# A change to a kernel

A Trainium2 kernel in raw Bass. Each change is traced through the code before it is run; then its result is given, and at the end why.

## The inputs

The reference program's inputs, by name, type and shape:

~~~text
x: float32 [32, 56, 128]
ctx_1024: float32 [32, 1500, 128]
L0_attn_w_qkv: float32 [128, 384]
L0_attn_proj_matrix: float32 [16, 8, 32]
L0_attn_w_out: float32 [128, 128]
L0_attn_b_out: float32 [128]
L0_xattn_Wq: float32 [128, 128]
L0_xattn_bq: float32 [128]
L0_xattn_Wk: float32 [128, 128]
L0_xattn_bk: float32 [128]
L0_xattn_Wv: float32 [128, 128]
L0_xattn_bv: float32 [128]
L0_xattn_Wo: float32 [128, 128]
L0_xattn_bo: float32 [128]
L0_ffn_W1: float32 [128, 512]
L0_ffn_b1: float32 [512]
L0_ffn_quantum_phases: float32 [512]
L0_ffn_quantum_weights_real: float32 [512]
L0_ffn_quantum_weights_imag: float32 [512]
L0_ffn_W2: float32 [512, 128]
L0_ffn_b2: float32 [128]
~~~

## The kernel

This version passes the check below. Parts that the changes do not touch are left out, as marked.

~~~python
from contextlib import ExitStack
import numpy as np
import concourse.bass as bass
from concourse import mybir
F32 = mybir.dt.float32
F16 = mybir.dt.float16
ALU = mybir.AluOpType
ACT = mybir.ActivationFunctionType
AX = mybir.AxisListType
P = 128
B, N, D = 32, 56, 128
S = 1500
# ... lines 13 to 16 left out
QUADS = B // 8
# ... lines 18 to 20 left out
HQ = H * N
KP = 125
KT = S // KP
KC = 3
CH = S // KC
MB = HQ // P
NM = MB * KC
# ... lines 28 to 30 left out
RING = 3
# ... lines 32 to 42 left out
for _name, _w in (("ident", P), ("wqT", P), ("wkT", P), ("wv", P), ("proj", H * FEAT), ("w_out", P),
# ... lines 44 to 46 left out
                  ("bk", 1), ("bv", 1), ("b1", 4), ("theta", 4), ("wr", 4), ("wi", 4)):
# ... lines 48 to 51 left out
def wait_past(engine, semaphore, count):
    if not isinstance(count, int) or count > 0:
        engine.wait_ge(semaphore, count)
def settle(engine, counter):
    engine.nop().then_inc(counter, 1)
STORE_ORDER = (0, 1, 3, 2)
END_SLOT = 2
X2T_STEPS = (2, 4, 6)
FBUF = 4
# ... lines 61 to 90 stand in the diff
    order = [("K", c) for c in range(KC)] + [("V", c) for c in range(KC)] + [("M", j) for j in range(NM)]
    return 2 + (order + [("X", 0)]).index((kind, i)) % 4
# ... lines 93 to 95 left out
        def w(name):
            at, width = PACK[name]
            return pack[:, at:at + width]
# ... lines 99 to 111 left out
def ln_stats(dve, src, stats, mv, sems, q):
    stats_done, var_ready, settled = sems
    for p in range(4):
        last = dve.bn_stats(stats[:, p, :], src[:, p * D:(p + 1) * D])
    last.then_inc(stats_done, 1)
    dve.wait_ge(stats_done, q + 1)
    settle(dve, settled)
    for p in range(4):
        last = dve.bn_aggr(mv[:, p, :], stats[:, p, :])
    last.then_inc(var_ready, 1)
def ln_apply(dve, src, dst, mv, std, rstd, std_ready, rstd_ready, q):
# ... lines 123 to 125 left out
    for p in range(4):
        last = dve.tensor_scalar(dst[:, p * D:(p + 1) * D], src[:, p * D:(p + 1) * D],
                                 mv[:, p, 0:1], rstd[:, p:p + 1], ALU.subtract, ALU.mult)
    return last
def decoder_block(nc, ctx_dram, x_dram, pack_dram, out_dram, m):
    pack, w, ident, eps, b2_all, wslots = (m[k] for k in ("pack", "w", "ident", "eps", "b2_all", "wslots"))
# ... lines 132 to 138 stand in the diff
        def sem(name):
            return stack.enter_context(nc.semaphore(name))
        wqp, wkp = sb("wqp", [P, H * FEAT]), sb("wkp", [P, H * FEAT])
        WkH, WkL = sb("WkH", [P, P], F16), sb("WkL", [P, P], F16)
        WvH, WvL = sb("WvH", [P, P], F16), sb("WvL", [P, P], F16)
# ... lines 144 to 161 left out
        qh = sb("qh", [P, B * SLOT], F16)
        ql = sb("ql", [P, B * SLOT], F16)
        q_stack = sb("q_stack", [96, G, B * SLOT], F16)
# ... lines 165 to 184 left out
        sp_settled, pool_settled, dve_settled = sem("sp_settled"), sem("pool_settled"), sem("dve_settled")
        mask_kv = w("maskKV").rearrange("p (e a c) -> p e a c", e=1, a=1).to_broadcast([P, 2, 8, 32])
# ... lines 187 to 193 stand in the diff
        v_ext = [sb(f"v_ext{i}", [P, KT, G, 48]) for i in range(2)]
        probs = sb("probs", [P, PBUF, HQ])
        mx = sb("mx", [P, NM])
        mrow = sb("mrow", [P, MB])
        m16, mT = sb("m16", [P, MB], F16), sb("mT", [MB, P], F16)
        ident16 = sb("ident16", [P, P], F16)
# ... lines 200 to 203 left out
        ready = {k: sem(f"unit_{k}") for k in "KVMXRY"}
        kh_done, kl_done, v_done, mx_done = sem("kh_done"), sem("kl_done"), sem("v_done"), sem("mx_done")
        m_fold, m_cast, m_ready, m_placed = sem("m_fold"), sem("m_cast"), sem("m_ready"), sem("m_placed")
        qd_ready, qm_ready, k_stacked = sem("qd_ready"), sem("qm_ready"), sem("k_stacked")
        s_ready, p_ready, pv_done = sem("s_ready"), sem("p_ready"), sem("pv_done")
        o_copied, r_inv, o_ready, y_added = sem("o_copied"), sem("r_inv"), sem("o_ready"), sem("y_added")
# ... lines 210 to 220 left out
        ln_stats_done, ln_var, ln_std, ln_rstd = ([sem(f"ln{k}_{what}") for k in (2, 3)]
# ... lines 222 to 228 left out
        UNITS = QUADS * G
        LAST = QUADS - 1
# ... lines 231 to 242 stand in the diff
                sp.dma_start(pack[:, 0:PACK_FIRST], pack_dram[:, 0:PACK_FIRST]).then_inc(pack_first, 16)
                sp.wait_ge(x_zeroed, 1)
                for e in range(2):
                    sp.dma_start(x_pairs[SLOT * e:SLOT * e + N, 0:4, :], x_view[e, :, 0:4, :]
                                 ).then_inc(x_first, 16)
                sp.dma_start(pack[:, PACK_FIRST:], pack_dram[:, PACK_FIRST:]).then_inc(pack_rest, 16)
                for e in range(2):
                    sp.dma_start(x_pairs[SLOT * e:SLOT * e + N, 4:, :], x_view[e, :, 4:, :]
                                 ).then_inc(x_rest, 16)
                def load(n, buf):
                    src = ctx_dram[bass.ds(n, 1), :, :].rearrange("o d s -> d (o s)")
                    sp.dma_start(c_in[:, buf, :], src).then_inc(c_loaded[buf], 16)
                load(0, 0)
                load(1, 1)
                def stack_q(q):
                    sp.wait_ge(ql_done, q + 1)
                    settle(sp, sp_settled)
                    wait_past(sp, q_stacked, q * 192)
                    if not isinstance(q, int):
                        settle(sp, sp_settled)
                    for c, part in enumerate((qh, ql, qh)):
                        for g in range(G):
                            sp.dma_start(q_stack[32 * c:32 * c + 32, g, bass.ds(q * QT, QT)],
                                         part[32 * g:32 * g + 32, bass.ds(q * QT, QT)]).then_inc(q_stacked, 16)
                stack_q(0)
                with sp.Fori(1, QUADS - 1) as q:
                    stack_q(q)
# ... lines 270 to 276 stand in the diff
                def place_m(n, u):
                    sp.wait_ge(m_ready, n + 1)
                    settle(sp, sp_settled)
                    sp.dma_start(q_diag[u][96:97, :].rearrange("o (r c) -> o r c", c=P), mT[:, :]).then_inc(m_placed, 16)
                sp.wait_ge(init, INIT)
                stack_k(0, 0)
                load(2, 0)
                sp.wait_ge(c_split, 2)
# ... lines 285 to 287 left out
                def body(b, u, stage2, load4):
                    if load4:
                        sp.wait_ge(c_split, b + 3)
                        settle(sp, sp_settled)
                        load(b + 4, u)
                    if stage2:
                        wait_past(sp, s_ready, b * KT)
                        settle(sp, sp_settled)
                        stack_k(b + 1, 1 - u)
                        place_m(b + 1, 1 - u)
                for b in range(2):
                    body(b, b, True, True)
                with sp.Fori(1, (B - 4) // 2) as i:
                    for u in range(2):
                        body(i * 2 + u, u, True, True)
                for b in range(B - 4, B):
                    body(b, b % 2, b + 1 < B, b + 4 < B)
                for count, q in enumerate(STORE_ORDER):
                    sp.wait_ge(out_ready, count + 1)
                    for e in range(2):
                        sp.dma_start(out_view[q, e, :, :, :],
                                     x_all[SLOT * e:SLOT * e + N, q, :].rearrange("r (p d) -> r p d", p=4)
                                     ).then_inc(stored, 16)
                sp.wait_ge(stored, QUADS * 32)
            @block.gpsimd
            def _(pool):
# ... lines 314 to 328 left out
                def add_b_out(q):
# ... lines 330 to 334 left out
                    nc.gpsimd.tensor_tensor(
                        xres[:, :].rearrange("p (a d) -> p a d", a=4), x_quad(q).rearrange("p (a d) -> p a d", a=4),
                        b_all[:, :].rearrange("p (o d) -> p o d", o=1).to_broadcast([P, 4, D]),
                        ALU.add).then_inc(xres_ready, 1)
# ... lines 339 to 344 left out
                def split(n, buf, half):
                    pool.wait_ge(c_loaded[buf], half * 16 + 16)
                    settle(pool, pool_settled)
                    nc.gpsimd.tensor_copy(c_hl[:, buf, 0, 0:S], c_in[:, buf, :]).then_inc(c_hi, 1)
                    pool.wait_ge(c_hi, n + 1)
                    nc.gpsimd.tensor_tensor(c_hl[:, buf, 1, 0:S], c_in[:, buf, :], c_hl[:, buf, 0, 0:S],
                                            ALU.subtract).then_inc(c_split, 1)
# ... lines 352 to 382 left out
                pool.wait_ge(ready["V"], KC)
                split(2, 0, 1)
                pool.wait_ge(q_stacked, 192 * QUADS)
                def body(b, pair, u, s1, s2, s3):
                    if s2:
                        wait_past(pool, s_ready, b * KT)
                        settle(pool, pool_settled)
                        diag_q(b + 1, 1 - u)
                    if s1:
                        pool.wait_ge(ready["M"], (b + 1) * NM)
                        settle(pool, pool_settled)
                        max_q(b + 2, u)
                    if s3:
                        pool.wait_ge(ready["V"], b * KC + 2 * KC)
                        split(b + 3, 1 - u, pair + 1 + u)
# ... lines 398 to 404 left out
                def add_b2(q):
                    pool.wait_ge(x2T_ps, q + 1)
                    xs = x_all[:, q, :].rearrange("p (a d) -> p a d", a=4)
                    nc.gpsimd.tensor_tensor(xs, xs, b2_all[:, :].rearrange("p (o d) -> p o d", o=1
                                                                           ).to_broadcast([P, 4, D]),
                                            ALU.add).then_inc(x2b_done, 1)
                for q in range(LAST):
                    add_b2(q)
                for k in range(UNITS):
                    pool.wait_ge(whole_ready, k + 1)
                    nc.gpsimd.tensor_tensor(turns[:, k % FBUF, :], turns[:, k % FBUF, :], whole[:, k % FBUF, :],
                                            ALU.subtract).then_inc(frac_ready, 1)
                add_b2(LAST)
            @block.scalar
            def _(act):
# ... lines 420 to 447 left out
                def denominators(q):
                    act.wait_ge(at_ps, q + 1)
                    nc.scalar.activation(den[:, :], banks[7], ACT.Identity, bias=eps_z[:, 0:1]).then_inc(den_done, 1)
# ... lines 451 to 456 left out
                def q_hi(q):
                    act.wait_ge(q_ps, q + 1)
                    nc.scalar.activation(qh[:, bass.ds(q * QT, QT)], banks[1], ACT.Identity,
                                         bias=w("bq")).then_inc(qh_done, 1)
                def exp(b, t):
                    act.wait_ge(s_ready, b * KT + t + 1)
                    wait_past(act, pv_done, b * KT + t - PBUF + 1)
                    nc.scalar.activation(probs[0:KP, t % PBUF, :].rearrange("p (a c) -> p a c", a=2),
                                         scores[t % 2][0:KP, :, 0:2 * GC], ACT.Exp, scale=SCALE).then_inc(p_ready, 1)
                def v_copy(n, i, u, bank):
                    act.wait_ge(ready["V"], n * 3 + i + 1)
                    nc.scalar.copy(v_ext[u][0:KP, 4 * i:4 * i + 4, :, 8:40],
                                   bank[0:KP, :].rearrange("p (t j c) -> p t j c", t=4, j=G)).then_inc(v_done, 1)
                def m_copy(n, bank):
# ... lines 471 to 482 stand in the diff
                with act.Fori(1, QUADS - 1) as q:
                    front(q, True, True)
# ... lines 485 to 494 stand in the diff
                act.wait_ge(turns_in, 1)
                nc.scalar.activation(ang[:, 3:5, :], ang[:, 1:3, :], ACT.Sin, scale=TWO_PI_BELOW).then_inc(sin_done, 1)
                root(QUADS - 1)
                x1_T(QUADS - 1)
# ... lines 499 to 519 stand in the diff
                                         bias=eps[:, 0:1]).then_inc(ln_std[k], 1)
                def x2_T(q):
# ... lines 522 to 528 stand in the diff
                body(B - 2, 0, False, True)
                root_f(0, 0, 4 * LAST, 1)
                body(B - 1, 1, False, False)
                def turn(k):
                    act.wait_ge(h_ps, k + 1)
                    nc.scalar.activation(turns[:, k % FBUF, :], banks[k % G], ACT.Identity,
# ... lines 535 to 537 left out
                for k in range(UNITS):
# ... lines 539 to 544 left out
                    if k == ROOT_UNIT:
                        root_f(0, 4 * LAST, 4 * QUADS, 2)
                    if k == ROOT_UNIT + 2:
                        x2_T(LAST)
                root_f(1, 0, 4 * LAST, LAST)
                root_f(1, 4 * LAST, 4 * QUADS, QUADS)
            @block.tensor
            def _(pe):
                pe.wait_ge(pack_first, 16)
                for i, name in enumerate(("wqT", "wkT")):
# ... lines 555 to 643 left out
                def unit(kind, i, n, u, bank, before):
                    if before is not None:
                        held, j, k = before
                        pe.wait_ge(DONE[held], k * PER[held] + j + 1)
                    if kind == "K":
                        if i == 0:
                            pe.wait_ge(c_split, n + 1)
                        for k, (wt, part) in enumerate(((WkH, 0), (WkH, 1), (WkL, 0))):
                            last = nc.tensor.matmul(bank[:, 0:CH], wt[:, :], c_hl[:, u, part, i * CH:(i + 1) * CH],
                                                    start=(k == 0), stop=(k == 2))
                    elif kind == "V":
                        for j in range(4):
                            at = (4 * i + j) * KP
# ... lines 657 to 669 stand in the diff
                    elif kind == "R":
                        pe.wait_ge(o_copied, n + 1)
                        nc.tensor.matmul(bank[:, 0:3 * N], w("selA"), o_sb[:, u, 0:3 * N], start=True, stop=True)
                        last = nc.tensor.matmul(bank[:, 3 * N:GC], w("selB"), o_sb[:, u, 3 * N:GC], start=True,
                                                stop=True)
                    else:
                        pe.wait_ge(o_ready, n * 2 + 2)
# ... lines 677 to 683 stand in the diff
                        pe.wait_ge(qd_ready, b + 1)
                        pe.wait_ge(m_placed, (b + 1) * 16)
                    wait_past(pe, p_ready, b * KT + t - 1)
# ... lines 687 to 691 left out
                def pv(b, t, u):
                    if t == 0:
                        pe.wait_ge(v_done, b * 3 + 3)
                        wait_past(pe, o_copied, b)
                    pe.wait_ge(p_ready, b * KT + t + 1)
                    for j in range(G):
                        at = j * GC
                        nc.tensor.matmul(O[32 * j:32 * j + 32, 0:3 * N], v_ext[u][0:KP, t, j, 0:32],
                                         probs[0:KP, t % PBUF, at:at + 3 * N], start=(t == 0), stop=(t == KT - 1),
                                         skip_group_check=True)
                    for j in range(G):
                        at = j * GC
                        last = nc.tensor.matmul(O[32 * j:32 * j + 16, 3 * N:GC], v_ext[u][0:KP, t, j, 32:48],
# ... lines 705 to 737 stand in the diff
                    for p in range(4):
                        last = nc.tensor.transpose(X2T_BANK[:, p * P:(p + 1) * P], x_all[:, q, p * D:(p + 1) * D],
                                                   ident)
                    last.then_inc(x2T_ps, 1)
                def hidden(k):
                    q, g = divmod(k, G)
# ... lines 744 to 748 left out
                def project(k):
                    q, g = divmod(k, G)
# ... lines 751 to 757 left out
                    if g == G - 1:
                        last.then_inc(f_ps, 1)
# ... lines 760 to 767 stand in the diff
                pe.wait_ge(pack_rest, 16)
                pe.wait_ge(split_done, 2)
# ... lines 770 to 772 left out
                early("K", 0, [0])
                queries(QUADS - 2)
                early("K", 0, range(1, KC))
                early("V", 0, range(KC))
                early("M", 0, range(0, 4))
                attend(QUADS - 1)
                early("M", 0, range(4, 8))
                out_projection(QUADS - 1)
                early("M", 0, range(8, 16))
                x1_T(QUADS - 1)
                early("M", 0, range(16, 19))
                queries(QUADS - 1)
                early("M", 0, range(19, NM))
                early("X", 0, [0])
                early("K1", 1, range(KC))
# ... lines 788 to 800 stand in the diff
                        unit("R", 0, B - 1, 1, ring[END_SLOT], None)
                        unit("Y", 0, B // 2 - 1, 0, ring[END_SLOT], None)
                    if k == ROOT_UNIT + 5:
                        x2_T(LAST)
# ... lines 805 to 809 left out
            def _(dve):
# ... lines 811 to 819 left out
                dve.memset(c_hl[:, :, :, S:S + 4], 0.0).then_inc(c_zeroed, 1)
                def feature(q, u):
# ... lines 822 to 827 left out
                    dve.scalar_tensor_tensor(dst, e_buf[:, u % 4, :], 1.0, relu_buf[:, u % 4, :], ALU.min,
                                             ALU.add).then_inc(feat_done, 1)
                def residual(q):
                    dve.wait_ge(yo_ps, q + 1)
                    dve.wait_ge(xres_ready, q + 1)
                    dve.tensor_tensor(xr[:, :], banks[1], xres[:, :], ALU.add).then_inc(xr_done, 1)
# ... lines 834 to 846 left out
                def q_lo(q):
                    dve.wait_ge(qh_done, q + 1)
                    dve.scalar_tensor_tensor(ql[:, bass.ds(q * QT, QT)], banks[1], w("bq"),
                                             qh[:, bass.ds(q * QT, QT)], ALU.add, ALU.subtract).then_inc(ql_done, 1)
# ... lines 851 to 877 left out
                for name, hi, lo in (("WkT", WkH, WkL), ("WvT", WvH, WvL)):
                    dve.tensor_tensor(lo[:, :], w(name), hi[:, :], ALU.subtract).then_inc(split_done, 1)
                for t in k_stack:
                    dve.memset(t[0:96, :, S:S + 4], 0.0).then_inc(init, 1)
                dve.memset(o_n[:, :, :, :], 0.0).then_inc(init, 1)
                steps = [0]
                def chain(ins):
                    ins.then_inc(c_step, 1)
                    steps[0] += 1
                    dve.wait_ge(c_step, steps[0])
# ... lines 888 to 890 left out
                chain(dve.tensor_scalar(n, n, ROUND, -ROUND, ALU.add, ALU.add))
                chain(dve.scalar_tensor_tensor(theta_r[:, :], n, -C1, theta, ALU.mult, ALU.add))
                chain(dve.scalar_tensor_tensor(theta_r[:, :], n, -C2, theta_r[:, :], ALU.mult, ALU.add))
                chain(dve.scalar_tensor_tensor(theta_r[:, :], n, -C3, theta_r[:, :], ALU.mult, ALU.add))
                chain(dve.tensor_scalar(f0, theta_r[:, :], INV2PI, None, ALU.mult))
                chain(dve.scalar_tensor_tensor(u_bias[:, :], w("b1"), 0.1 * INV2PI, f0, ALU.mult, ALU.add))
                chain(dve.tensor_scalar(f0, f0, 0.5, -0.5, ALU.min, ALU.max))
                chain(dve.tensor_scalar(f1, f0, 0.25, None, ALU.add))
                chain(dve.tensor_scalar(n, f1, ROUND, -ROUND, ALU.add, ALU.add))
                dve.tensor_tensor(f1, f1, n, ALU.subtract).then_inc(turns_in, 1)
                front(1, True)
# ... lines 902 to 918 stand in the diff
                                      ALU.max).then_inc(m_fold, 1)
                    dve.wait_ge(m_fold, n + 1)
                    wait_past(dve, ready["X"], n)
                    dve.tensor_scalar(m16[:, 0:MB], mrow[:, :], -1.0 / SHIFT, None, ALU.mult).then_inc(m_cast, 1)
                def invert(b, u, bank):
                    dve.wait_ge(ready["R"], b + 1)
                    dve.reciprocal(r_sb[:, u, :], bank[:, 0:GC]).then_inc(r_inv, 1)
                def scale_o(b, u):
                    dve.wait_ge(r_inv, b + 1)
                    dve.tensor_tensor(o_n[:, :, u, 0:N], o_sb[:, u, :].rearrange("p (s n) -> p s n", s=4),
                                      r_sb[:, u, :].rearrange("p (s n) -> p s n", s=4), ALU.mult).then_inc(o_ready, 1)
                def add_y(pair, bank):
                    dve.wait_ge(ready["Y"], pair + 1)
                    xs = x_pairs[:, bass.ds(pair, 1), :].rearrange("p o d -> p (o d)")
                    dve.tensor_tensor(xs, bank[:, 0:D], xs, ALU.add).then_inc(y_added, 1)
                def o_copy(b, u):
# ... lines 935 to 944 stand in the diff
                    m_max(0, i, banks[early_bank("M", i)])
                    if i == 3:
# ... lines 947 to 950 left out
                    if i == 12:
                        normalise(QUADS - 1)
# ... lines 953 to 959 stand in the diff
                chain(dve.tensor_tensor(ang[:, 5, :], ang[:, 5, :], ang[:, 6, :], ALU.add))
                chain(dve.scalar_tensor_tensor(s_coef[:, :], ang[:, 5, :], 0.1, w("wi"), ALU.mult, ALU.mult))
                def stats_of(k, pairs):
                    for a in pairs:
                        last = dve.bn_stats(stats_f[:, a, :], x_pairs[:, a, :])
                    last.then_inc(ln_stats_done[k], 1)
                def variances(k, pairs, count):
                    dve.wait_ge(ln_stats_done[k], count)
                    for a in pairs:
                        last = dve.bn_aggr(mv_f[:, k, a, :], stats_f[:, a, :])
                    last.then_inc(ln_var[k], 1)
                def invert_std(k, pairs, count):
                    dve.wait_ge(ln_std[k], count)
                    dve.reciprocal(rstd_f[:, k, pairs[0]:pairs[-1] + 1], std_f[:, k, pairs[0]:pairs[-1] + 1]
                                   ).then_inc(ln_rstd[k], 1)
                    dve.wait_ge(ln_rstd[k], count)
                def normalised(k, q):
                    for a in range(4 * q, 4 * q + 4):
                        last = dve.tensor_scalar(x_pairs[:, a, :], x_pairs[:, a, :], mv_f[:, k, a, 0:1],
                                                 rstd_f[:, k, a:a + 1], ALU.subtract, ALU.mult)
# ... lines 980 to 1013 stand in the diff
                body(B - 1, B // 2 - 1, 1, False, False, True)
                def rounded(k):
                    dve.wait_ge(turns_ready, k + 1)
                    wait_past(dve, frac_ready, k - FBUF + 1)
                    dve.tensor_scalar(whole[:, k % FBUF, :], turns[:, k % FBUF, :], ROUND, -ROUND, ALU.add,
                                      ALU.add).then_inc(whole_ready, 1)
                def modulated(k):
                    dve.wait_ge(sine_ready, k + 1)
                    dve.scalar_tensor_tensor(z[:, k % FBUF, :], sine[:, k % FBUF, :], s_coef[:, k % G:k % G + 1],
                                             banks[k % G], ALU.mult, ALU.add).then_inc(z_ready, 1)
                def relu(k):
# ... lines 1025 to 1027 left out
                    dve.tensor_scalar(hid[k // G % 2][:, k % G, :], z[:, k % FBUF, :], w("b1")[:, k % G:k % G + 1], 0.0,
                                      ALU.add, ALU.max).then_inc(hid_ready, 1)
                def sum3(q):
                    dve.wait_ge(f_ps, q + 1)
                    dve.wait_ge(x2b_done, q + 1)
                    dve.tensor_tensor(x_all[:, q, :], F_BANKS[q % 2], x_all[:, q, :], ALU.add).then_inc(y_done, 1)
                    dve.wait_ge(y_done, q + 1)
                    pairs = range(4 * q, 4 * q + 4)
# ... lines 1036 to 1041 stand in the diff
                scale_o(B - 1, 1)
                for k in range(UNITS):
                    modulated(k)
# ... lines 1045 to 1047 left out
                    if k == 0:
                        add_y(last_pair, ring[END_SLOT])
                    if k == 1:
                        dve.wait_ge(y_added, last_pair + 1)
                        stats_of(0, last_quad)
                        variances(0, last_quad, 2)
                    if k == ROOT_UNIT:
                        invert_std(0, last_quad, 2)
                        normalised(0, LAST).then_inc(x2_done, 1)
                    if k >= G + 2 and k % G == 2:
                        sum3(k // G - 1)
                invert_std(1, early, 1)
                normalised(1, 0).then_inc(out_ready, 1)
                sum3(LAST)
                normalised(1, 1).then_inc(out_ready, 1)
                invert_std(1, last_quad, 2)
                normalised(1, LAST).then_inc(out_ready, 1)
                normalised(1, 2).then_inc(out_ready, 1)
def pack_inputs(i):
    t = {name: np.zeros((P, width), np.float32) for name, (_, width) in PACK.items()}
    f = {k: np.asarray(v) for k, v in i.items()}
    part = np.arange(P)
    t["ident"][part, part] = 1
# ... lines 1071 to 1077 left out
    for h in range(H):
        j, s = divmod(h, 4)
        at = 32 * j + (8 + 8 * s if s < 3 else 0)
        t["WoSlots"][at:at + HD, s * P:(s + 1) * P] = f["L0_xattn_Wo"].T[h * HD:(h + 1) * HD]
    t["selA"][32 * (part // 32), part] = 1
    t["selB"][32 * (part // 32) + 8, part] = 1
    for h in range(4):
        t["maskKV"][32 * h:32 * h + 32, 8 * h:8 * h + 8] = 1
    for h in range(4):
        t["maskQ"][part % 32 // HD == h, h] = 1
    for h in range(H):
        t["maskM"][part // HD == h, h] = 1
    t["W1"][:] = f["L0_ffn_W1"]
    t["W2"][:] = f["L0_ffn_W2"].reshape(4, P, D).transpose(1, 0, 2).reshape(P, 4 * D)
    for name, key in (("bq", "L0_xattn_bq"), ("bk", "L0_xattn_bk"), ("bv", "L0_xattn_bv")):
        t[name][:, 0] = f[key]
    for name, key in (("b1", "L0_ffn_b1"), ("theta", "L0_ffn_quantum_phases"),
                      ("wr", "L0_ffn_quantum_weights_real"), ("wi", "L0_ffn_quantum_weights_imag")):
        t[name][:] = f[key].reshape(4, P).T
    for n, key in enumerate(("L0_attn_b_out", "L0_xattn_bo", "L0_ffn_b2")):
        t["rows"][0, n * P:(n + 1) * P] = f[key]
    return np.ascontiguousarray(np.concatenate([t[name] for name in PACK], axis=1))
# ... lines 1100 to 1106 stand in the diff
    out = nc.dram_tensor("out", (B, N, D), F32, kind="ExternalOutput").ap()
    build(nc, *drams, out)
    return run_bass_kernel_spmd(nc, [arrays], core_ids=[0]).results[0]["out"]
~~~

## The check

Each version is built for the chip and then run in the instruction-level simulator with its race detector on. The run must end, and the outputs must be finite and agree with the reference within bounds. A version can fail by a data race, a semaphore race, a deadlock, NaN or inf, wrong values, a read of memory that it has not written, or a refusal by the build. The simulator fills memory that was never written with NaN and refuses most reads of bytes that still belong to an earlier tile.

## Change 1, to the kernel above

~~~diff
--- before.py
+++ after.py
@@ -61,30 +61,46 @@
 PROJECT_LAG = 5
 AHEAD = 2
 ROOT_UNIT = 4
-M_COUNTS = (2, 2, 3, 2, 3, 2, 3, 2, 2)
-V_STEPS, Y_STEP = (0, 2, 4), 6
-X_STEP = 11
-TAIL = [("K", c) for c in range(KC)]
-def unit_plan(u):
-    steps = [[] for _ in range(KT)]
-    m = 0
-    for t, count in enumerate(M_COUNTS, start=1):
-        for _ in range(count):
-            steps[t].append(("M", m))
-            m += 1
-    for i, t in enumerate(V_STEPS):
-        steps[t].append(("V", i))
-    steps[X_STEP].append(("X", 0))
-    steps[0].insert(0, ("R", 0))
-    if u == 0:
-        steps[Y_STEP].insert(0, ("Y", 0))
+EARLY_M = 14
+U1_SHIFT = 1
+M_ORDER = [(r, c) for c in range(KC) for r in range(MB)]
+PLAN = ((("M1", "M1"), ()), (("V",), ("M1",)), (("R", "M1"), ("K",)), (("M1",), ("V",)),
+        (("M1",), ("K",)), (("M1",), ("V",)), (("K",), ("M2",)), (("M2",), ("X", "M2")),
+        (("Y", "M2"), ("M2", "M2")), (("M2", "M2"), ("M2",)), (("M2",), ("M2",)), (("M2", "M2"), ("M2",)))
+FIRST_COUNTS = (3, 3, 3, 3, 2)
+def unit_plan(u, first=False):
+    made = {"M1": 0 if first else EARLY_M}
+    steps = []
+    for t, parts in enumerate(PLAN):
+        step = []
+        for part in range(2):
+            kinds = list(parts[part])
+            if first and part == 0 and t < len(FIRST_COUNTS):
+                kinds += ["M1"] * FIRST_COUNTS[t]
+            units = []
+            for kind in kinds:
+                if kind == "Y" and u:
+                    continue
+                units.append((kind, made.get(kind, 0)))
+                made[kind] = made.get(kind, 0) + 1
+            step.append(units)
+        steps.append(step)
+    assert made["M1"] == NM and made["M2"] == EARLY_M and made["V"] == made["K"] == KC
     return steps
+def active(kind, s1, s2, before):
+    return {"K": s1, "M2": s1, "R": before, "Y": before}.get(kind, s2)
 def ring_slots():
-    rounds = [[unit for step in unit_plan(u) for unit in step] + TAIL for u in range(2)]
-    first, second = len(rounds[0]), len(rounds[1])
-    skip = -(first + second) % RING
-    return [{unit: k % RING for k, unit in enumerate(rounds[0])},
-            {unit: (first + k + (skip if unit in TAIL else 0)) % RING for k, unit in enumerate(rounds[1])}]
+    rounds = {}
+    for u, first in ((0, False), (1, False), (0, True)):
+        rounds[u, first] = [unit for step in unit_plan(u, first) for part in step for unit in part]
+    return {key: {unit: (k + key[0] * U1_SHIFT) % RING for k, unit in enumerate(units)}
+            for key, units in rounds.items()}
+def left_in_ring(slots, u, first, s1, s2, before):
+    left = {}
+    for (kind, i), slot in slots[u, first].items():
+        if active(kind, s1, s2, before):
+            left[slot] = (kind, i)
+    return left
 def early_bank(kind, i):
     if kind == "K1":
         return 4 + i
@@ -132,7 +148,7 @@
     x_all, psum, banks, u_bias, s_coef = (m[k] for k in ("x_all", "psum", "banks", "u_bias", "s_coef"))
     x_pairs = x_all[:, :, :].rearrange("p q (a d) -> p (q a) d", a=4)
     slots = ring_slots()
-    plans = [unit_plan(0), unit_plan(1)]
+    plans = {(u, first): unit_plan(u, first) for u, first in slots}
     with ExitStack() as stack:
         def sb(name, shape, dt=F32):
             return stack.enter_context(nc.sbuf_tensor(name, shape, dt))
@@ -187,7 +203,8 @@
         x_view = x_dram.rearrange("(a e) n d -> e n a d", e=2)
         c_in = sb("c_in", [P, 2, S])
         c_hl = sb("c_hl", [P, 2, 2, S + 4], F16)
-        kh, kl = sb("kh", [P, S], F16), sb("kl", [P, S], F16)
+        kh = [sb(f"kh{i}", [P, S], F16) for i in range(2)]
+        kl = [sb(f"kl{i}", [P, S], F16) for i in range(2)]
         k_stack = [sb(f"k_stack{i}", [P, G, S + 4], F16) for i in range(2)]
         q_diag = [sb(f"q_diag{i}", [P, HQ], F16) for i in range(2)]
         q_max = [sb(f"q_max{i}", [P, HQ], F16) for i in range(2)]
@@ -231,12 +248,12 @@
         W1, W2 = w("W1"), w("W2").rearrange("p (g n) -> p g n", g=G)
         out_view = out_dram.rearrange("(q p e) n d -> q e n p d", q=QUADS, e=2)
         X2T_BANK, F_BANKS = banks[5], (banks[4], banks[7])
-        assert 4 + slots[1]["R", 0] != 5
+        assert 4 + slots[1, False]["R", 0] != 5
         scores = [psum[:, 0:2, :], psum[:, 2:4, :]]
         ring = banks[4:7]
         O = banks[7]
-        PER = {"K": 3, "V": 3, "M": NM, "X": 1, "R": 1, "Y": 1}
-        DONE = {"K": kl_done, "V": v_done, "M": mx_done, "X": m_ready, "R": r_inv, "Y": y_added}
+        PER = {"K": KC, "V": KC, "M1": NM, "M2": NM, "X": 1, "R": 1, "Y": 1}
+        DONE = {"K": kl_done, "V": v_done, "M1": mx_done, "M2": mx_done, "X": m_ready, "R": r_inv, "Y": y_added}
         with nc.Block() as block:
             @block.sync
             def _(sp):
@@ -270,7 +287,7 @@
                 def stack_k(n, u):
                     sp.wait_ge(kl_done, (n + 1) * KC)
                     settle(sp, sp_settled)
-                    for c, part in enumerate((kh, kh, kl)):
+                    for c, part in enumerate((kh[u], kh[u], kl[u])):
                         for g in range(G):
                             sp.dma_start(k_stack[u][32 * c:32 * c + 32, g, 0:S],
                                          part[32 * g:32 * g + 32, :]).then_inc(k_stacked, 16)
@@ -471,12 +488,12 @@
                     act.wait_ge(ready["X"], n + 1)
                     wait_past(act, m_placed, n * 16)
                     nc.scalar.copy(mT[:, :], bank.bitcast(F16)[0:MB, 0:P]).then_inc(m_ready, 1)
-                def k_hi(n, i, bank):
+                def k_hi(n, i, u, bank):
                     act.wait_ge(ready["K"], n * 3 + i + 1)
                     if i == 0:
-                        wait_past(act, ready["M"], n * NM)
-                        wait_past(act, k_stacked, n * 192)
-                    nc.scalar.activation(kh[:, i * CH:(i + 1) * CH], bank[:, 0:CH], ACT.Identity,
+                        wait_past(act, ready["M"], (n - 1) * NM)
+                        wait_past(act, k_stacked, (n - 1) * 192)
+                    nc.scalar.activation(kh[u][:, i * CH:(i + 1) * CH], bank[:, 0:CH], ACT.Identity,
                                          bias=w("bk")).then_inc(kh_done, 1)
                 x_T(0)
                 front(0, False, True)
@@ -485,10 +502,10 @@
                 front(QUADS - 1, True, False)
                 x1_T(QUADS - 2)
                 act.wait_ge(init, INIT)
-                k_hi(0, 0, banks[early_bank("K", 0)])
+                k_hi(0, 0, 0, banks[early_bank("K", 0)])
                 q_hi(QUADS - 2)
                 for i in range(1, KC):
-                    k_hi(0, i, banks[early_bank("K", i)])
+                    k_hi(0, i, 0, banks[early_bank("K", i)])
                 for i in range(KC):
                     v_copy(0, i, 0, banks[early_bank("V", i)])
                 denominators(QUADS - 1)
@@ -499,21 +516,21 @@
                 q_hi(QUADS - 1)
                 m_copy(0, banks[early_bank("X", 0)])
                 for i in range(KC):
-                    k_hi(1, i, banks[early_bank("K1", i)])
-                def body(b, u, s1, s2):
+                    k_hi(1, i, 1, banks[early_bank("K1", i)])
+                def body(b, u, s1, s2, first=False):
                     for t in range(KT):
                         exp(b, t)
-                        for kind, i in plans[u][t]:
+                        for kind, i in plans[u, first][t][0] + plans[u, first][t][1]:
+                            bank = ring[slots[u, first][kind, i]]
                             if kind == "V" and s2:
-                                v_copy(b + 1, i, 1 - u, ring[slots[u][kind, i]])
+                                v_copy(b + 1, i, 1 - u, bank)
                             if kind == "X" and s2:
-                                m_copy(b + 1, ring[slots[u][kind, i]])
+                                m_copy(b + 1, bank)
+                            if kind == "K" and s1:
+                                k_hi(b + 2, i, u, bank)
                         if not s2:
                             if t in X2T_STEPS:
                                 x2_T(X2T_STEPS.index(t))
-                    if s1:
-                        for i in range(3):
-                            k_hi(b + 2, i, ring[slots[u]["K", i]])
                 def root_f(k, lo, hi, count):
                     act.wait_ge(ln_var[k], count)
                     nc.scalar.activation(std_f[:, k, lo:hi], mv_f[:, k, lo:hi, 1], ACT.Sqrt,
@@ -522,7 +539,7 @@
                     act.wait_ge(x2T_ps, q + 1)
                     nc.scalar.copy(x2T[:, q, :], X2T_BANK).then_inc(x2T_sb, 1)
                 for b in range(2):
-                    body(b, b % 2, True, True)
+                    body(b, b % 2, True, True, b == 0)
                 with act.Fori(1, B // 2 - 1) as i:
                     for u in range(2):
                         body(i * 2 + u, u, True, True)
@@ -657,13 +674,14 @@
                             for k, (part, wt) in enumerate(((0, WvH), (1, WvH), (0, WvL))):
                                 last = nc.tensor.matmul(bank[:, j * P:(j + 1) * P], c_hl[:, u, part, at:at + P],
                                                         wt[:, :], start=(k == 0), stop=(k == 2))
-                    elif kind == "M":
-                        r, c = divmod(i, KC)
+                    elif kind in ("M1", "M2"):
+                        r, c = M_ORDER[i]
+                        if r == 0:
+                            pe.wait_ge(kh_done, n * KC + c + 1)
                         if i == 0:
-                            pe.wait_ge(kh_done, n * KC + KC)
                             pe.wait_ge(qm_ready, n + 1)
                         last = nc.tensor.matmul(bank[:, 0:CH], q_max[u][:, r * P:(r + 1) * P],
-                                                kh[:, c * CH:(c + 1) * CH], start=True, stop=True)
+                                                kh[u][:, c * CH:(c + 1) * CH], start=True, stop=True)
                     elif kind == "X":
                         pe.wait_ge(m_cast, n + 1)
                         last = nc.tensor.transpose(bank.bitcast(F16)[0:MB, 0:P], m16[:, :], ident16[:, :])
@@ -677,7 +695,7 @@
                         for s in range(4):
                             last = nc.tensor.matmul(bank[:, 0:D], o_n[:, s, :, :].rearrange("p e n -> p (e n)"),
                                                     wslots[:, s, :], start=(s == 0), stop=(s == 3))
-                    last.then_inc(ready[kind], 1)
+                    last.then_inc(ready[kind[0]], 1)
                 def score(b, t, u):
                     if t == 0:
                         pe.wait_ge(k_stacked, (b + 1) * 16 * 12)
@@ -705,33 +723,35 @@
                                                 probs[0:KP, t % PBUF, at + 3 * N:at + GC], start=False,
                                                 stop=(t == KT - 1), skip_group_check=True)
                     last.then_inc(pv_done, 1)
-                def body(b, pair, u, s1, s2, before):
-                    held = [("X", 0, b)] * RING
-                    for c in range(KC):
-                        if s2:
-                            held[slots[1 - u]["K", c]] = ("K", c, b + 1)
+                def of_batch(kind, b, pair):
+                    return {"K": b + 2, "M2": b + 2, "R": b - 1, "Y": pair - 1}.get(kind, b + 1)
+                def body(b, pair, u, s1, s2, before, held):
+                    first = not before
+                    held = dict(held)
                     def go(kind, i):
-                        n = {"K": b + 2, "R": b - 1, "Y": pair - 1}.get(kind, b + 1)
-                        if {"K": s1, "R": before, "Y": before}.get(kind, s2):
-                            slot = slots[u][kind, i]
-                            unit(kind, i, n, u if kind == "K" else 1 - u, ring[slot], held[slot])
+                        if active(kind, s1, s2, before):
+                            n, slot = of_batch(kind, b, pair), slots[u, first][kind, i]
+                            unit(kind, i, n, u if kind in ("K", "M2") else 1 - u, ring[slot], held[slot])
                             held[slot] = (kind, i, n)
                     lag = 1 if s2 else 3
                     for t in range(KT):
                         score(b, t, u)
                         if not s2 and t in X2T_STEPS:
                             x2_T(X2T_STEPS.index(t))
-                        half = (len(plans[u][t]) + 1) // 2
-                        for kind, i in plans[u][t][:half]:
+                        for kind, i in plans[u, first][t][0]:
                             go(kind, i)
+                        if t == 0 and before:
+                            pv(b - 1, KT - 1, 1 - u)
                         if t >= lag:
                             pv(b, t - lag, u)
-                        for kind, i in plans[u][t][half:]:
+                        for kind, i in plans[u, first][t][1]:
                             go(kind, i)
-                    for c in range(KC):
-                        go("K", c)
-                        if c < lag:
-                            pv(b, KT - lag + c, u)
+                    if not s2:
+                        for t in range(KT - lag, KT):
+                            pv(b, t, u)
+                def held_by(b, pair, u, s1, s2, before):
+                    left = left_in_ring(slots, u, not before, s1, s2, before)
+                    return {slot: (kind, i, of_batch(kind, b, pair)) for slot, (kind, i) in left.items()}
                 def x2_T(q):
                     pe.wait_ge(x2_done, q + 1)
                     wait_past(pe, x2T_sb, q)
@@ -760,8 +780,8 @@
                 def early(kind, n, units):
                     for i in units:
                         bank = early_bank(kind, i)
-                        unit(kind[0], i, n, n, banks[bank], held[bank])
-                        held[bank] = (kind[0], i, n)
+                        unit({"K1": "K", "M": "M1"}.get(kind, kind), i, n, n, banks[bank], held[bank])
+                        held[bank] = ({"K1": "K", "M": "M1"}.get(kind, kind), i, n)
                 held = [None] * 8
                 pe.wait_ge(init, INIT)
                 pe.wait_ge(c_zeroed, 1)
@@ -788,13 +808,14 @@
                 pe.wait_ge(ql_done, QUADS)
                 pe.wait_ge(row_done, 3)
                 pe.wait_ge(o_zeroed, 1)
-                for b in range(2):
-                    body(b, 0, b % 2, True, True, b > 0)
+                body(0, 0, 0, True, True, False, {s: held[4 + s] for s in range(RING)})
+                body(1, 0, 1, True, True, True, held_by(0, 0, 0, True, True, False))
                 with pe.Fori(1, B // 2 - 1) as i:
-                    for u in range(2):
-                        body(i * 2 + u, i, u, True, True, True)
-                for b in range(B - 2, B):
-                    body(b, b // 2, b % 2, b + 2 < B, b + 1 < B, True)
+                    body(i * 2, i, 0, True, True, True, held_by(i * 2 - 1, i - 1, 1, True, True, True))
+                    body(i * 2 + 1, i, 1, True, True, True, held_by(i * 2, i, 0, True, True, True))
+                last = B // 2 - 1
+                body(B - 2, last, 0, False, True, True, held_by(B - 3, last - 1, 1, True, True, True))
+                body(B - 1, last, 1, False, False, True, held_by(B - 2, last, 0, False, True, True))
                 pe.wait_ge(p_ready, B * KT)
                 for k in range(UNITS + PROJECT_LAG):
                     if k == G:
@@ -902,17 +923,19 @@
                 with dve.Fori(2, QUADS - 1) as q:
                     front(q, True)
                 front(QUADS - 1, True, True)
-                def k_lo(n, i, bank):
+                def k_lo(n, i, u, bank):
                     dve.wait_ge(kh_done, n * 3 + i + 1)
                     if i == 0:
-                        wait_past(dve, k_stacked, n * 192)
-                    dve.scalar_tensor_tensor(kl[:, i * CH:(i + 1) * CH], bank[:, 0:CH], w("bk"),
-                                             kh[:, i * CH:(i + 1) * CH], ALU.add, ALU.subtract).then_inc(kl_done, 1)
+                        wait_past(dve, k_stacked, (n - 1) * 192)
+                    dve.scalar_tensor_tensor(kl[u][:, i * CH:(i + 1) * CH], bank[:, 0:CH], w("bk"),
+                                             kh[u][:, i * CH:(i + 1) * CH], ALU.add, ALU.subtract).then_inc(kl_done, 1)
                 def m_max(n, i, bank):
                     dve.wait_ge(ready["M"], n * NM + i + 1)
                     if i == 0:
                         wait_past(dve, m_fold, n)
-                    dve.tensor_reduce(mx[:, i:i + 1], bank[:, 0:CH], AX.X, ALU.max).then_inc(mx_done, 1)
+                    r, c = M_ORDER[i]
+                    dve.tensor_reduce(mx[:, r * KC + c:r * KC + c + 1], bank[:, 0:CH], AX.X,
+                                      ALU.max).then_inc(mx_done, 1)
                 def m_row(n):
                     dve.wait_ge(mx_done, (n + 1) * NM)
                     dve.tensor_reduce(mrow[:, :], mx[:, :].rearrange("p (r c) -> p r c", c=KC), AX.X,
@@ -935,10 +958,10 @@
                     dve.wait_ge(pv_done, b * KT + KT)
                     dve.tensor_copy(o_sb[:, u, :], O[:, 0:GC]).then_inc(o_copied, 1)
                 normalise(QUADS - 2)
-                k_lo(0, 0, banks[early_bank("K", 0)])
+                k_lo(0, 0, 0, banks[early_bank("K", 0)])
                 q_lo(QUADS - 2)
                 for i in range(1, KC):
-                    k_lo(0, i, banks[early_bank("K", i)])
+                    k_lo(0, i, 0, banks[early_bank("K", i)])
                 dve.wait_ge(row_ps, 2)
                 dve.tensor_tensor(wslots[0:1, 0, :], banks[0][0:1, 0:P], m["bo_row"], ALU.add).then_inc(row_done, 1)
                 for i in range(NM):
@@ -953,7 +976,7 @@
                 m_row(0)
                 q_lo(QUADS - 1)
                 for i in range(KC):
-                    k_lo(1, i, banks[early_bank("K1", i)])
+                    k_lo(1, i, 1, banks[early_bank("K1", i)])
                 dve.wait_ge(sin_done, 1)
                 chain(dve.tensor_tensor(ang[:, 5, :], cs, w("wr"), ALU.mult))
                 chain(dve.tensor_tensor(ang[:, 6, :], sn, w("wi"), ALU.mult))
@@ -980,34 +1003,44 @@
                     return last
                 early = range(4 * LAST)
                 def body(b, pair, u, s1, s2, before):
+                    first = not before
+                    late = []
+                    def split_late():
+                        while late:
+                            i = late.pop()
+                            k_lo(b + 2, i, u, ring[slots[u, first]["K", i]])
                     for t in range(KT):
-                        for kind, i in plans[u][t]:
-                            if kind in "MRY":
-                                bank = ring[slots[u][kind, i]]
-                            if kind == "M" and s2:
-                                m_max(b + 1, i, bank)
-                                if i == NM - 1:
-                                    m_row(b + 1)
-                                    if not s1:
-                                        dve.wait_ge(y_added, 4 * LAST)
-                                        stats_of(0, early)
-                                        variances(0, early, 1)
-                            if kind == "R" and before:
-                                invert(b - 1, 1 - u, bank)
-                                scale_o(b - 1, 1 - u)
-                            if kind == "Y" and before:
-                                add_y(pair - 1, bank)
-                    for i in range(KC):
-                        if s1:
-                            k_lo(b + 2, i, ring[slots[u]["K", i]])
-                        if i == 0:
-                            o_copy(b, u)
+                        for part in range(2):
+                            for kind, i in plans[u, first][t][part]:
+                                bank = ring[slots[u, first][kind, i]]
+                                if kind == "M1" and s2:
+                                    m_max(b + 1, i, bank)
+                                    split_late()
+                                    if i == NM - 1:
+                                        m_row(b + 1)
+                                        if not s1:
+                                            dve.wait_ge(y_added, 4 * LAST)
+                                            stats_of(0, early)
+                                            variances(0, early, 1)
+                                if kind == "M2" and s1:
+                                    m_max(b + 2, i, bank)
+                                    split_late()
+                                if kind == "R" and before:
+                                    invert(b - 1, 1 - u, bank)
+                                    scale_o(b - 1, 1 - u)
+                                if kind == "Y" and before:
+                                    add_y(pair - 1, bank)
+                                if kind == "K" and s1:
+                                    late.append(i)
+                            if t == 0 and part == 0 and before and s2:
+                                o_copy(b - 1, 1 - u)
                 for b in range(2):
                     body(b, 0, b, True, True, b > 0)
                 with dve.Fori(1, B // 2 - 1) as i:
                     for u in range(2):
                         body(i * 2 + u, i, u, True, True, True)
                 body(B - 2, B // 2 - 1, 0, False, True, True)
+                o_copy(B - 2, 0)
                 invert_std(0, early, 1)
                 for q in range(LAST):
                     normalised(0, q).then_inc(x2_done, 1)
@@ -1036,6 +1069,7 @@
                     stats_of(1, pairs)
                     variances(1, pairs, q + 1)
                 last_pair, last_quad = B // 2 - 1, range(4 * LAST, 4 * QUADS)
+                o_copy(B - 1, 1)
                 for k in range(AHEAD):
                     rounded(k)
                 invert(B - 1, 1, ring[END_SLOT])
@@ -1100,7 +1134,7 @@
 def kernel(**inputs):
     import concourse.bacc as bacc
     from concourse.bass_utils import run_bass_kernel_spmd
-    nc = bacc.Bacc("TRN2", target_bir_lowering=False, num_devices=1)
+    nc = bacc.Bacc("TRN2", target_bir_lowering=False, num_devices=1, dynamic_dma_scratch_size=1024)
     arrays = {"ctx_in": np.ascontiguousarray(np.asarray(inputs["ctx_1024"]).transpose(0, 2, 1)), "x_in": np.ascontiguousarray(inputs["x"]),
               "pack_in": pack_inputs(inputs)}
     drams = [nc.dram_tensor(name, a.shape, F32, kind="ExternalInput").ap() for name, a in arrays.items()]
~~~

### Trace

1. Hunks in order.
   - Plans: `PLAN`, `EARLY_M`, `M_ORDER` and `left_in_ring` replace the fixed plan and the K tail. `plans` is keyed by (u, first).
   - Buffers: `kh` and `kl` become two [P, 1500] F16 tiles each.
   - The assert and the `PER`/`DONE` keys follow; `stack_k` reads `kh[u]`, `kl[u]`.
   - ACT: `k_hi` takes u, waits one batch less on `ready["M"]` and `k_stacked`, and moves into the t loop.
   - PE: M is split into M1/M2, waits per chunk on `kh_done`, `held` passes between bodies, and the last `pv` slips into the next body.
   - DVE: `k_lo` is deferred, `m_max` writes permuted columns, `o_copy` moves.
   - The builder gets `dynamic_dma_scratch_size=1024`.

2. Plan counts. HQ=896, MB=7, NM=21, KT=12. `PLAN` holds 7 M1, 14 M2, 3 V, 3 K, and one each of R, X, Y. 14+7=21, and with `first` 0+7+(3+3+3+3+2)=21, so the assert holds. The rounds have 30 units (u=0), 29 (u=1) and 44 (first). R in u=1 has index 4, slot (4+1)%3=2, bank 6, so the `!= 5` assert holds.

3. Is a ring slot rewritten before it is read? For u=0: K0 is index 6 (slot 0), M1_18 7, V1 8, M1_19 9. M1_19 waits for `kl_done` of K0. DVE runs `m_max` of M1_18, then `split_late`, so it arrives. K1 (10) and K2 (13) share slot 1, and M1_20 (11) triggers K1's split. K2 is split after M2_0 (14), before X (16) needs slot 1. The first round also has only M1_20 and V2 between K1 and K2. No cycle there.

4. Across bodies, body 0 inherits `held[4..6]`, the K1 units of batch 1: `kl_done` 4, 5, 6. Body B-2 leaves Y in slot 0, X in 1, M1_20 in 2. Body B-1's R uses slot 2 and waits for `mx_done`. `x2_T` writes bank 5, last holding X; score(B-1,0) waited `m_placed`, after `m_copy`.

5. Are M2's operands present? In body b, M2 works on n=b+2 with `q_max[u]`, `kh[u]`. It waits `qm_ready` n+1; Pool's `max_q(b+2, u)` waits `ready["M"]` (b+1)*21, completed in body b-1. i=0 and 7 wait for chunks 0 and 1; M1 starts at i=14, r=0, waiting for chunk 2. `m_max(n, 0)` waits `m_fold` n, met since `m_row(b+1)` precedes it on DVE. `mx` is folded before reuse.

6. Delayed `pv(b-1, 11)`: it reads `v_ext[1-u]` in body b at t=0. ACT overwrites that in `v_copy(b+1, ...)` only after `ready["V"]`, from a PE unit at t=1. The Trainium skill's tensor engine page has matmuls completing in program order, so that closes. `o_copy(b-1)` follows DVE's t=0 part 0, and `pv(b, 0)` waits `o_copied` b. Batches B-2 and B-1 get their explicit copies.

7. New waits on kh and kl. For n, the previous owner of `kh[u]` is n-2. `ready["M"]` (n-1)*21 covers its M reads and `k_stacked` (n-1)*192 its DMAs, if that count can only come from batches 0..n-2. Can it?

8. Before the change, `k_hi(n)` waited `k_stacked` n*192, as did `k_lo(n)`. `stack_k(n)` starts with `sp.wait_ge(kl_done, (n + 1) * KC)`, so each stack began only after the previous stack had landed. That indirect wait kept one batch of twelve DMAs in flight on `k_stacked`.

9. After the change, first trip: SP issues `stack_k(0, 0)`. `k_hi(1)` and `k_lo(1)` call `wait_past` with 0, which emits nothing. SP then meets `c_split` 2 and 3, and `kl_done` 6; `s_ready` at b=0 is skipped. Their producers do not wait for `k_stacked`: K1 waits `c_split` and its held bank, Pool's split waits on c_loaded and V. Whether the twelve DMAs of `stack_k(1, 1)` can be issued while those of stack 0 are unfinished is open here: `c_split` 3 also waits for `load(2, 0)`, which SP issues behind stack 0. If they can, PE's `pe.wait_ge(k_stacked, 192)` for score(0,0) could be met by a mixture. Lines 285 to 287 are left out and may hold another SP wait; the middle trip does not depend on them.

10. Middle trip, b=5. SP body 4 issued stack 5 (total 1152), then `place_m(5)`. SP body 5 waits `c_split` 8, `s_ready` 60, `kl_done` 21. `s_ready` 60 says batch 4's scores finished, needing only `k_stacked` 960. `kl_done` 21 is batch 6's split, whose new wait is (6-1)*192=960. `m_ready` 6 comes from X and M, reading kh rather than the stack. No printed wait demands 1152 before stack 6 issues. PE's score(5,0) waits 1152 and does not precede stack 6.

11. Does the shared SP queue close it? The DMA page of the Trainium skill says completion is not FIFO per issuing engine, and that two in-flight DMAs sharing one semaphore let a wait pass early. `settle` is a nop and waits for nothing. `stack_q` has `wait_past(sp, q_stacked, q * 192)` for exactly this hazard; `stack_k` has no such line. The `k_hi`/`k_lo` waits at 960 are safe: stack 5 issues after `s_ready` 48 and `kl_done` 18, but in turn nothing forces stack 4 to have landed then, so they carry the same ambiguity.

12. Remaining places. Y at t=8 follows R at t=2, with `o_ready` b reached. DVE's `y_added` 12 wait at B-2 precedes `add_y(14)`, but 14 additions are already done. The kh/kl growth is 6000 bytes per partition, with a smaller DMA scratch; the total cannot be formed from what is printed.

13. Weighing: ring, M2 and tail check out. The fault is the lost ordering between successive `stack_k` batches on `k_stacked`. It exists on the middle trips as an unordered increment beside a wait, even if usual timing hides stale data. The forecast is a semaphore race, reported at `k_stacked`; the stale k_stack read would be its consequence.

Verdict before the run: it fails with a semaphore race (chance of passing: 17 in 100).

### Result

The version failed with a semaphore race.

~~~text
SemaphoreRace: PE (I-2224) waits for semaphore $170 k_stacked >= 384, which can be met by SP (I-244) (incremented it to 208), SP (I-245) (incremented it to 224), SP (I-246) (incremented it to 240), SP (I-247) (incremented it to 256), SP (I-248) (incremented it to 272), SP (I-249) (incremented it to 288), SP (I-250) (incremented it to 304), SP (I-251) (incremented it to 320), SP (I-252) (incremented it to 336), SP (I-253) (incremented it to 352), SP (I-254) (incremented it to 368), SP (I-255) (incremented it to 384) and also by SP (I-245) (incremented it to 224), SP (I-246) (incremented it to 240), SP (I-247) (incremented it to 256), SP (I-248) (incremented it to 272), SP (I-249) (incremented it to 288), SP (I-250) (incremented it to 304), SP (I-251) (incremented it to 320), SP (I-252) (incremented it to 336), SP (I-253) (incremented it to 352), SP (I-254) (incremented it to 368), SP (I-2
~~~

## Trying a fix

Step 11 found this: `stack_k` lacks the wait that `stack_q` has. The message's counts 208 to 384 belong to `stack_k(1, 1)`; PE's wait is `score(1, 0)`. Its second list is cut, but likely ends in DMAs of `stack_k(2, 0)`, issued while I-244 is unfinished.

~~~diff
--- before.py
+++ after.py
@@ -286,4 +286,6 @@
                     stack_q(q)
                 def stack_k(n, u):
+                    wait_past(sp, k_stacked, n * 192)
+                    settle(sp, sp_settled)
                     sp.wait_ge(kl_done, (n + 1) * KC)
                     settle(sp, sp_settled)
~~~

Each stack now starts after all earlier increments of `k_stacked`, so none can stand in for one that PE, ACT or DVE counted. The awaited DMAs are already issued and wait on nothing later, so no cycle arises. `kh` and `kl` stay doubled. The remaining risk is a second fault hidden behind this one, in the moved `o_copy`, the ring or the tail; tracing those by the printed lines finds none. Chance of passing: 84 in 100.

The patched version passed the check.

The pass confirms that the direct wait in `stack_k` closes the race, and shows no second fault in the moved `o_copy`, ring or tail; the patched version was not run on a chip. It cures the fault and keeps the doubled `kh` and `kl`. It gives up overlap between the DMAs of successive stacks. One `k_stacked` semaphore per buffer, with PE, ACT and DVE counts to match, would be another place to mend.

## Why change 1 failed

By the Trainium skill's DMA page, completion is not FIFO per issuing engine, and DMAs in flight that share a semaphore can let a wait pass early. Before the change, `k_hi` and `k_lo` waited `n * 192`, so the `kl_done` count that releases `stack_k(n)` implied that all earlier stacks had landed. On a chip the failing version could read a partly filled `k_stack`; that was not run.

The trace in hindsight. Steps 8 and 10 decided it: the removed indirect order, then a trip where nothing printed holds back the next stack. Recounted, 960, 1152, 60 and 21 all stand.

Step 11 is false in "The `k_hi`/`k_lo` waits at 960 are safe": as its own sentence goes on to show, stack 5 can be issued with stack 4 still in flight, so 960 was ambiguous too. In the patched version stack 5 waits for 960 before its first DMA.

Step 9's early race at 192 rested on printed waits, with lines left out. The message names 384 and shows the increments of `stack_k(1, 1)` landed, while PE's earlier wait for 192 was not reported, so there was no race at 192. The pass settles the ring, M2 and space doubts for the simulator and the build.

To carry over. When double-buffering relaxes a consumer's wait by one batch, check whether that wait also kept DMAs of successive batches on one semaphore from being in flight together, and look for what else orders the next issue after them, by a direct wait or through other waits, or for a semaphore of its own for each batch in flight.
